# A change to a kernel

A Trainium2 kernel in Tile for eight cores. Each change is traced through the code before it is run; then its result is given, and at the end why.

## The inputs

From the reference program:

~~~python
kernel_name = 'mk_prb_d1_jaxref_r2_d10c29'
_drawn_inputs = setup_float32
def setup_float32(seed: int=0):
    np.random.seed(seed)
    _w = jnp.asarray
    def _L0_attn_setup():
        import jax, jax.numpy as jnp
        import numpy as np
        B, S, D, H = (4, 1024, 512, 16)
        HD = D // H
        key = jax.random.key(0)
        ks = jax.random.split(key, 5)
        s = 1.0 / np.sqrt(D)
        return {'x': jax.random.normal(ks[0], (B, S, D), dtype=jnp.float32), 'W_attn': jax.random.normal(ks[1], (D, 3 * D), dtype=jnp.float32) * s, 'b_attn': jnp.zeros((3 * D,), dtype=jnp.float32), 'W_proj': jax.random.normal(ks[2], (D, D), dtype=jnp.float32) * s, 'b_proj': jnp.zeros((D,), dtype=jnp.float32)}
    _L0_attn_in = _L0_attn_setup()
    def _L0_ffn_setup():
        import jax, jax.numpy as jnp
        import numpy as np
        BLOCK = 16
        _GRID = jnp.array([0.0, 0.5, 1.0, 1.5, 2.0, 3.0, 4.0, 6.0], dtype=jnp.float32)
        _MID = jnp.array([0.25, 0.75, 1.25, 1.75, 2.5, 3.5, 5.0], dtype=jnp.float32)
        def fp4_quant_dequant(x):
            shape = x.shape
            xb = x.reshape(shape[:-1] + (shape[-1] // BLOCK, BLOCK))
            scale = jnp.max(jnp.abs(xb), axis=-1, keepdims=True) / 6.0
            scale = jnp.maximum(scale, jnp.float32(1e-12))
            xn = xb / scale
            idx = jnp.searchsorted(_MID, jnp.abs(xn))
            q = _GRID[idx] * jnp.sign(xn) * scale
            return q.reshape(shape)
        def fp4_linear(x, w):
            xq = fp4_quant_dequant(x)
            wq = fp4_quant_dequant(w)
            return jnp.einsum('bsk,nk->bsn', xq, wq)
        key = jax.random.key(0)
        k1, k2, k3, k4 = jax.random.split(key, 4)
        H, I = (512, 1408)
        x = jax.random.normal(k1, (4, 2048, H), dtype=jnp.float32)
        w_gate = jax.random.normal(k2, (I, H), dtype=jnp.float32) * 0.02
        w_up = jax.random.normal(k3, (I, H), dtype=jnp.float32) * 0.02
        w_down = jax.random.normal(k4, (H, I), dtype=jnp.float32) * 0.02
        return {'x': x, 'w_gate': w_gate, 'w_up': w_up, 'w_down': w_down}
    _L0_ffn_in = _L0_ffn_setup()
    _d = {'L0_attn_x': _L0_attn_in['x'], 'L0_attn_W_attn': _L0_attn_in['W_attn'], 'L0_attn_b_attn': _L0_attn_in['b_attn'], 'L0_attn_W_proj': _L0_attn_in['W_proj'], 'L0_attn_b_proj': _L0_attn_in['b_proj'], 'L0_ffn_w_gate': _L0_ffn_in['w_gate'], 'L0_ffn_w_up': _L0_ffn_in['w_up'], 'L0_ffn_w_down': _L0_ffn_in['w_down']}
    _x0 = _d['L0_attn_x']
    _d['L0_attn_x'] = jax.random.normal(jax.random.fold_in(jax.random.key(0), 1), (8, 1024, 512), dtype=_x0.dtype)
    del _x0
    return _d
def setup_float32(seed=0):
    import zlib
    import numpy as np
    out = dict(_drawn_inputs(seed))
    spreads = {'L0_attn_b_attn': (0.0, 0.1), 'L0_attn_b_proj': (0.0, 0.1)}
    factors = {}
    for name, (base, spread) in spreads.items():
        noise = np.random.default_rng([zlib.crc32(name.encode()), seed]).standard_normal(out[name].shape)
        drawn = base * np.exp(spread * noise) if base else spread * noise
        out[name] = jnp.asarray(drawn.astype(out[name].dtype))
    for name, factor in factors.items():
        out[name] = (out[name] * factor).astype(out[name].dtype)
    return out
def setup_inputs():
    return {k: jnp.asarray(v).astype(jnp.bfloat16) for k, v in setup_float32(0).items()}
~~~

## The kernel

This version passes the check below.

~~~python
from contextlib import ExitStack
import concourse.bass as bass
from concourse import mybir
from concourse.masks import make_identity
BF = mybir.dt.bfloat16
F = mybir.dt.float32
I16 = mybir.dt.int16
I32 = mybir.dt.int32
A = mybir.AluOpType
ACT = mybir.ActivationFunctionType
X = mybir.AxisListType.X
S, D, H, HD, I = 1024, 512, 16, 32, 1408
NT = S // 128
SCALE = HD ** -0.5
SAFE = 110000.0
RG = [list(range(8))]
def input_shard_spec():
    mesh = ("core_a", "core_b", "hbm")
    return {
        "L0_attn_x": (mesh, None, None),
        "L0_ffn_w_gate": (mesh, None),
        "L0_ffn_w_up": (mesh, None),
        "L0_ffn_w_down": (mesh, None),
    }
def quant_chain(nc, pool, src, dst, G, B, tag, floor=1e-12, off=False):
    N = G * 16 * B
    def v4(t, n=16):
        return t[:, : G * n * B].rearrange("p (g e b) -> p g e b", g=G, b=B)
    t0 = pool.tile([128, N], BF, name=f"q0{tag}")
    t1 = pool.tile([128, N], BF, name=f"q1{tag}")
    t2 = pool.tile([128, N], BF, name=f"q2{tag}")
    mm = pool.tile([128, N // 2], BF, name=f"q3{tag}")
    sc = pool.tile([128, G * B], BF, name=f"q4{tag}")
    rf = pool.tile([128, G * B], BF, name=f"q5{tag}")
    a = v4(t0)
    nc.vector.tensor_scalar(t0[:].bitcast(I16), src.bitcast(I16), 0x7FFF, None, op0=A.bitwise_and)
    yield
    m = v4(mm, 8)
    nc.vector.tensor_tensor(m, a[:, :, 0:8, :], a[:, :, 8:16, :], op=A.max)
    yield
    nc.vector.tensor_tensor(m[:, :, 0:4, :], m[:, :, 0:4, :], m[:, :, 4:8, :], op=A.max)
    nc.vector.tensor_tensor(m[:, :, 0:2, :], m[:, :, 0:2, :], m[:, :, 2:4, :], op=A.max)
    yield
    nc.vector.tensor_tensor(m[:, :, 0:1, :], m[:, :, 0:1, :], m[:, :, 1:2, :], op=A.max)
    s3 = sc[:].rearrange("p (g b) -> p g b", g=G)
    nc.vector.tensor_scalar(s3, m[:, :, 0, :], 1.0 / 6.0, floor, op0=A.mult, op1=A.max)
    with nc.allow_low_precision(reason="block scale reciprocal, rounded to bf16"):
        nc.vector.reciprocal(rf[:], sc[:])
    yield
    sb = s3[:, :, None, :].to_broadcast([128, G, 16, B])
    rb = rf[:].rearrange("p (g b) -> p g b", g=G)[:, :, None, :].to_broadcast([128, G, 16, B])
    srcv = src.rearrange("p (g e b) -> p g e b", g=G, b=B)
    nc.vector.tensor_tensor(v4(t1), srcv, rb, op=A.mult)
    yield
    nc.vector.tensor_scalar(t0[:].bitcast(I16), t1[:].bitcast(I16), 0x7F80, None, op0=A.bitwise_and)
    nc.vector.tensor_scalar(t0[:], t0[:], 1.0, 96.0, op0=A.max, op1=A.mult)
    yield
    nc.vector.tensor_tensor(t2[:], t1[:], t0[:], op=A.add)
    yield
    nc.vector.tensor_tensor(t2[:], t2[:], t0[:], op=A.subtract)
    yield
    eng = nc.gpsimd if off else nc.vector
    eng.tensor_tensor(dst.rearrange("p (g e b) -> p g e b", g=G, b=B), v4(t2), sb, op=A.mult)
    yield
def drain(gen):
    for _ in gen:
        pass
def kernel(tc, ins, outs):
    body(tc, ins, outs, force_slow=False)
def body(tc, ins, outs, force_slow):
    nc = tc.nc
    out = outs[0]
    x = ins["L0_attn_x"]
    es = ExitStack()
    with es:
        sb = es.enter_context(tc.sbuf_pool(name="sb", bufs=1))
        wallg = sb.tile([128, 8, 1408], BF, name="wallg")
        walld = sb.tile([128, 8, 704], BF, name="walld")
        xt = sb.tile([128, NT, 512], BF, name="xt")
        wpt = sb.tile([128, 4, 512], BF, name="wpt")
        xqT = sb.tile([128, 4, S], BF, name="xqT")
        qk = sb.tile([128, 8, S], BF, name="qk")
        vv = sb.tile([128, NT, H, 33], BF, name="vv")
        xc = sb.tile([128, NT, 512], F, name="xc")
        xn = sb.tile([128, NT, 512], BF, name="xn")
        sendg = sb.tile([128, 1408], BF, name="sendg")
        sendd = sb.tile([128, 704], BF, name="sendd")
        cb = sb.tile([128, 512], F, name="cb")
        flag = sb.tile([1, 1], I32, name="flag")
        ident = sb.tile([128, 128], BF, name="ident")
        dags = [nc.dram_tensor(f"ag{t}", [8, 128, 512], BF) for t in range(NT)]
        cc = es.enter_context(
            tc.collective(replica_groups=RG, shared_outs=[wallg[:], walld[:]] + [d[:] for d in dags], sems=NT + 2)
        )
        def tp(pool, dst, src, t0, t1, eng):
            for t in range(t0, t1, 2):
                pt = pool.tile([128, 4, 256], BF, name="pt")
                for u in range(2):
                    for kc in range(4):
                        nc.tensor.transpose(
                            pt[:, kc, 128 * u : 128 * u + 128], src[:, t + u, 128 * kc : 128 * kc + 128], ident[:]
                        )
                if eng is nc.scalar:
                    nc.scalar.copy(dst[:, :, 128 * t : 128 * t + 256], pt[:])
                else:
                    nc.vector.tensor_copy(dst[:, :, 128 * t : 128 * t + 256], pt[:])
        with tc.sbuf_pool(name="pa", bufs=1) as pa, tc.psum_pool(name="ppa", bufs=3) as ppa:
            gu = pa.tile([128, 3, 512], BF, name="gu")
            wd = pa.tile([128, 704], BF, name="wd")
            wat = pa.tile([128, 4, 1536], BF, name="wat")
            brow = pa.tile([12, 128], BF, name="brow")
            bprow = pa.tile([1, 512], BF, name="bprow")
            nc.gpsimd.memset(gu[64:128, 2, :], 0.0)
            xr = x[:, :, :].rearrange("o (t p) d -> p (o t) d", p=128)
            wg, wu = ins["L0_ffn_w_gate"], ins["L0_ffn_w_up"]
            wdn = ins["L0_ffn_w_down"]
            nc.sync.dma_start(out=xt[:, 0:2, :], in_=xr[:, 0:2, :])
            nc.scalar.dma_start(out=xt[:, 2:4, :], in_=xr[:, 2:4, :])
            nc.sync.dma_start(out=gu[:, 0, :], in_=wg[0:128, :])
            nc.scalar.dma_start(out=gu[48:128, 1, :], in_=wu[0:80, :])
            nc.sync.dma_start(out=gu[0:48, 1, :], in_=wg[128:176, :])
            nc.scalar.dma_start(out=gu[0:96, 2, :], in_=wu[80:176, :])
            nc.sync.dma_start(out=xt[:, 4:8, :], in_=xr[:, 4:8, :])
            nc.sync.dma_start(out=wd[0:64, :], in_=wdn[:, 0:704])
            nc.sync.dma_start(out=wd[64:128, :], in_=wdn[:, 704:1408])
            wsrc = ins["L0_attn_W_attn"][:, :].rearrange("(b kc el) n -> el b kc n", kc=4, el=4)
            for el in range(4):
                nc.sync.dma_start(out=wat[32 * el : 32 * el + 32, :, :], in_=wsrc[el])
            nc.sync.dma_start(out=brow[:], in_=ins["L0_attn_b_attn"][:].rearrange("(c p) -> c p", p=128))
            nc.sync.dma_start(out=bprow[:], in_=ins["L0_attn_b_proj"][:].rearrange("(o n) -> o n", o=1))
            nc.sync.dma_start(out=wpt[:], in_=ins["L0_attn_W_proj"][:, :].rearrange("(k p) n -> p k n", p=128))
            make_identity(nc, ident[:])
            mhalf = pa.tile([128, NT], F, name="mhalf")
            nc.gpsimd.memset(mhalf[:], -0.5)
            ones = pa.tile([1, 128], BF, name="ones")
            nc.gpsimd.memset(ones[:], 1.0)
            blk = pa.tile([128, 4], BF, name="blk")
            nc.gpsimd.memset(blk[:], 0.0)
            for h in range(4):
                nc.gpsimd.memset(blk[32 * h : 32 * h + 32, h : h + 1], 1.0)
            st = pa.tile([128, NT, 6], F, name="st")
            ag = pa.tile([128, NT, 2], F, name="ag")
            rs = pa.tile([128, NT], F, name="rs")
            nb = pa.tile([128, NT], F, name="nb")
            xnT = pa.tile([128, 4, S], BF, name="xnT")
            def stats(t0, t1):
                for t in range(t0, t1):
                    nc.vector.bn_stats(st[:, t, :], xt[:, t, :])
                    nc.vector.bn_aggr(ag[:, t, :], st[:, t, :])
                nc.vector.tensor_scalar(rs[:, t0:t1], ag[:, t0:t1, 1], 1e-5, None, op0=A.add)
                nc.gpsimd.tensor_tensor(rs[:, t0:t1], rs[:, t0:t1], mhalf[:, t0:t1], op=A.pow)
                nc.vector.scalar_tensor_tensor(
                    nb[:, t0:t1], ag[:, t0:t1, 0], -1.0, rs[:, t0:t1], op0=A.mult, op1=A.mult
                )
            def apply(t, eng):
                o = xn[:, t, :].rearrange("p (e b) -> p b e", e=16)
                i = xt[:, t, :].rearrange("p (b e) -> p b e", e=16)
                if eng is nc.scalar:
                    nc.scalar.activation(o, i, ACT.Identity, scale=rs[:, t : t + 1], bias=nb[:, t : t + 1])
                else:
                    nc.vector.tensor_scalar(o, i, rs[:, t : t + 1], nb[:, t : t + 1], op0=A.mult, op1=A.add)
            bps = ppa.tile([128, 12], BF, name="pt")
            nc.tensor.transpose(bps[:], brow[:], ident[0:12, 0:12])
            bcol = pa.tile([128, 8], F, name="bcol")
            bvb = pa.tile([128, 4, 128], BF, name="bvb")
            wp = pa.tile([128, 2240], BF, name="wp")
            wq = pa.tile([128, 2240], BF, name="wq")
            stats(0, 4)
            for t in range(4):
                apply(t, nc.vector if t % 2 else nc.scalar)
            tp(ppa, xnT, xn, 0, 2, nc.scalar)
            tp(ppa, xnT, xn, 2, 4, nc.vector)
            nc.vector.tensor_copy(bcol[:], bps[:, 0:8])
            for k in range(3):
                nc.scalar.copy(
                    wp[:, 512 * k : 512 * k + 512].rearrange("p (e b) -> p b e", e=16),
                    gu[:, k, :].rearrange("p (b e) -> p b e", e=16),
                )
            nq = ppa.tile([128, 256], F, name="nq", bufs=1)
            sqs = [pa.tile([128, S], BF, name=f"sq{c}") for c in range(8)]
            def qk_chunk(c, hf):
                ps = ppa.tile([128, 512], F, name="mm")
                for kc in range(4):
                    nc.tensor.matmul(
                        ps[:],
                        wat[:, kc, 128 * c : 128 * c + 128],
                        xnT[:, kc, 512 * hf : 512 * hf + 512],
                        start=kc == 0,
                        stop=kc == 3,
                    )
                cs = slice(512 * hf, 512 * hf + 512)
                nc.scalar.activation(qk[:, c, cs], ps[:], ACT.Identity, bias=bcol[:, c : c + 1])
                nc.gpsimd.tensor_tensor(sqs[c][:, cs], qk[:, c, cs], qk[:, c, cs], op=A.mult)
            def norms(c, hf):
                for t in range(4 * hf, 4 * hf + 4):
                    j = 32 * c + 4 * t
                    nc.tensor.matmul(
                        nq[:, j : j + 4],
                        sqs[c][:, 128 * t : 128 * t + 128],
                        blk[:],
                        start=(c == 0 and t == 0),
                        stop=True,
                        skip_group_check=True,
                    )
            def v_tile(t):
                ps = ppa.tile([128, 512], F, name="mm")
                for kc in range(4):
                    nc.tensor.matmul(
                        ps[:],
                        xnT[:, kc, 128 * t : 128 * t + 128],
                        wat[:, kc, 1024:1536],
                        start=kc == 0,
                        stop=kc == 3,
                    )
                nc.scalar.copy(vv[:, t, :, 0:32], ps[:].rearrange("p (h d) -> p h d", d=32))
                nc.gpsimd.memset(vv[:, t, :, 32:33], 1.0)
            stats(4, 8)
            for c in range(4):
                qk_chunk(c, 0)
            for t in range(4, 8):
                apply(t, nc.vector)
            for c in range(4, 8):
                qk_chunk(c, 0)
            tp(ppa, xnT, xn, 4, 8, nc.vector)
            drain(quant_chain(nc, pa, wp[:, 0:1536], wq[:, 0:1536], 3, 32, "w"))
            nc.scalar.copy(
                wp[:, 1536:2240].rearrange("p (e b) -> p b e", e=16),
                wd[:].rearrange("p (b e) -> p b e", e=16),
            )
            for c in range(0, 4):
                qk_chunk(c, 1)
                norms(c, 0)
            for kp in range(2):
                pt = ppa.tile([128, 1024], BF, name="pt")
                for kk in range(2):
                    kc = 2 * kp + kk
                    for k in range(3):
                        n = 128 if k < 2 else 96
                        nc.tensor.transpose(
                            pt[:, 352 * kk + 128 * k : 352 * kk + 128 * k + n],
                            wq[0:n, 512 * k + 128 * kc : 512 * k + 128 * kc + 128],
                            ident[0:n, 0:n],
                        )
                nc.vector.tensor_copy(
                    sendg[:, 704 * kp : 704 * kp + 704].rearrange("p (k e b) -> p k e b", k=4, b=11),
                    pt[:, 0:704].rearrange("p (k b e) -> p k e b", k=4, b=11),
                )
            inc = cc.remote_dma_broadcast_einops(
                wallg[:], sendg[:], remote_sem=cc.sems[NT], repeat="R p f -> S p R f"
            )
            cc.wait_inc(cc.sems[NT], inc, acquire=[wallg[:]])
            for c in range(4, 8):
                qk_chunk(c, 1)
                norms(c, 0)
            drain(quant_chain(nc, pa, wp[:, 1536:2240], wq[:, 1536:2240], 1, 44, "d"))
            for t in range(4):
                v_tile(t)
                norms(2 * t, 1)
                norms(2 * t + 1, 1)
            pt = ppa.tile([128, 1024], BF, name="pt")
            dq = wq[:, 1536:2240]
            for c in range(5):
                nc.tensor.transpose(pt[:, 64 * c : 64 * c + 64], dq[0:64, 128 * c : 128 * c + 128], ident[0:64, 0:64])
            nc.tensor.transpose(pt[0:64, 320:384], dq[0:64, 640:704], ident[0:64, 0:64])
            pt2 = ppa.tile([128, 1024], BF, name="pt")
            nc.tensor.transpose(pt2[64:128, 0:64], dq[64:128, 0:64], ident[64:128, 64:128])
            for c in range(5):
                o = 64 + 128 * c
                nc.tensor.transpose(
                    pt2[:, 64 * c + 64 : 64 * c + 128], dq[64:128, o : o + 128], ident[64:128, 64:128]
                )
            for dst, src in (
                (sendd[:, 0:320], pt[:, 0:320]),
                (sendd[0:64, 320:384], pt[0:64, 320:384]),
                (sendd[64:128, 320:384], pt2[64:128, 0:64]),
                (sendd[:, 384:704], pt2[:, 64:384]),
            ):
                nc.vector.tensor_scalar(dst, src, 0.5, None, op0=A.mult)
            inc = cc.remote_dma_broadcast_einops(
                walld[:], sendd[:], remote_sem=cc.sems[NT + 1], repeat="R p f -> S p R f"
            )
            cc.wait_inc(cc.sems[NT + 1], inc, acquire=[walld[:]])
            xq = pa.tile([128, 4, 512], BF, name="xq")
            qx = quant_chain(
                nc, pa, xn[:, 0:4, :].rearrange("p t d -> p (t d)"), xq[:].rearrange("p t d -> p (t d)"), 4, 32, "x"
            )
            next(qx)
            nc.vector.tensor_copy(bvb[:], bps[:, 8:12, None].to_broadcast([128, 4, 128]))
            for t in range(4, 8):
                v_tile(t)
            m2 = pa.tile([128, 2], BF, name="m2")
            nc.vector.tensor_reduce(m2[:], nq[:].rearrange("p (a n) -> p a n", a=2), axis=X, op=A.max)
            mt = ppa.tile([1, 256], F, name="mm")
            nc.tensor.matmul(mt[:, 0:128], m2[:, 0:1], ident[:], start=True, stop=True)
            nc.tensor.matmul(mt[:, 128:256], m2[:, 1:2], ident[:], start=False, stop=True, skip_group_check=True)
            mx = pa.tile([1, 2], F, name="mx")
            nc.vector.tensor_reduce(mx[:], mt[:].rearrange("p (a n) -> p a n", a=2), axis=X, op=A.max)
            pr = pa.tile([1, 1], F, name="pr")
            nc.vector.tensor_tensor(pr[:], mx[:, 0:1], mx[:, 1:2], op=A.mult)
            nc.vector.tensor_scalar(flag[:], pr[:], -1.0 if force_slow else SAFE, None, op0=A.is_le)
            cbp = ppa.tile([128, 512], F, name="mm")
            for c in range(4):
                nc.tensor.matmul(cbp[:], bvb[:, c, :], wpt[:, c, :], start=c == 0, stop=False)
            nc.tensor.matmul(cbp[:], ones[:], bprow[:], start=False, stop=True)
            nc.vector.tensor_copy(cb[:], cbp[:])
            for t in range(NT):
                nc.gpsimd.tensor_tensor(xc[:, t, :], xt[:, t, :], cb[:], op=A.add)
            drain(qx)
            tp(ppa, xqT, xq, 0, 2, nc.scalar)
            tp(ppa, xqT, xq, 2, 4, nc.scalar)
        safe = nc.values_load(flag[0:1, 0:1], min_val=0, max_val=1)
        with tc.If(safe == 0):
            with tc.sbuf_pool(name="psl", bufs=2) as sl, tc.psum_pool(name="pps", bufs=1) as pps:
                for qt in range(NT):
                    ys = sl.tile([128, 512], BF, name="ys")
                    K = 128 * (qt + 1)
                    for h in range(H):
                        c, r = h // 4, 32 * (h % 4)
                        sp = pps.tile([128, 1024], F, name="sp")
                        for k0 in range(0, K, 512):
                            k1 = min(K, k0 + 512)
                            nc.tensor.matmul(
                                sp[:, k0:k1],
                                qk[r : r + 32, c, 128 * qt : 128 * qt + 128],
                                qk[r : r + 32, 4 + c, k0:k1],
                                start=True,
                                stop=True,
                            )
                        ss = sl.tile([128, 1024], F, name="ss")
                        nc.vector.tensor_copy(ss[:, 0:K], sp[:, 0:K])
                        nc.gpsimd.affine_select(
                            ss[:, K - 128 : K], ss[:, K - 128 : K], pattern=[[-1, 128]], compare_op=A.is_ge,
                            fill=-1e38, base=0, channel_multiplier=1,
                        )
                        nm = sl.tile([128, 1], F, name="nm")
                        nc.vector.tensor_reduce(nm[:], ss[:, 0:K], axis=X, op=A.max)
                        nc.vector.tensor_scalar(nm[:], nm[:], -SCALE, None, op0=A.mult)
                        pb = sl.tile([128, 1024], BF, name="pb")
                        ls = sl.tile([128, 1], F, name="ls")
                        nc.scalar.activation(
                            pb[:, 0:K], ss[:, 0:K], ACT.Exp, bias=nm[:], scale=SCALE, accum_out=ls[:]
                        )
                        ptp = pps.tile([128, 1024], BF, name="ptp")
                        for k in range(qt + 1):
                            nc.tensor.transpose(
                                ptp[:, 128 * k : 128 * k + 128], pb[:, 128 * k : 128 * k + 128], ident[:]
                            )
                        pts = sl.tile([128, 1024], BF, name="pts")
                        nc.vector.tensor_copy(pts[:, 0:K], ptp[:, 0:K])
                        yp = pps.tile([128, 32], F, name="yp")
                        for k in range(qt + 1):
                            nc.tensor.matmul(
                                yp[:], pts[:, 128 * k : 128 * k + 128], vv[:, k, h, 0:32], start=k == 0, stop=k == qt
                            )
                        nc.vector.reciprocal(ls[:], ls[:])
                        nc.vector.tensor_scalar(ys[:, 32 * h : 32 * h + 32], yp[:], ls[:], None, op0=A.mult)
                    ytp = pps.tile([128, 512], BF, name="ytp")
                    for kc in range(4):
                        nc.tensor.transpose(
                            ytp[:, 128 * kc : 128 * kc + 128], ys[:, 128 * kc : 128 * kc + 128], ident[:]
                        )
                    yts = sl.tile([128, 512], BF, name="yts")
                    nc.vector.tensor_copy(yts[:], ytp[:])
                    op = pps.tile([128, 512], F, name="op")
                    for kc in range(4):
                        nc.tensor.matmul(
                            op[:], yts[:, 128 * kc : 128 * kc + 128], wpt[:, kc, :], start=kc == 0, stop=kc == 3
                        )
                    nc.vector.tensor_tensor(xc[:, qt, :], xc[:, qt, :], op[:], op=A.add)
                nc.vector.memset(qk[:, 0:4, :], 0.0)
                nc.vector.memset(vv[:, :, :, 0:32], 0.0)
        pb2 = es.enter_context(tc.sbuf_pool(name="pb2", bufs=2))
        pp = es.enter_context(tc.psum_pool(name="pp", bufs=1))
        pid = nc.sync.partition_id()
        ys = {}
        hTs = {}
        hbs = {}
        y_ready = set()
        def attention(tiles):
            t0, nt = tiles[0], len(tiles)
            q0, W = 128 * t0, 128 * nt
            nk = t0 + nt
            ya = pb2.tile([128, nt, 512], BF, name=f"ya{t0}", bufs=1)
            for j, t in enumerate(tiles):
                ys[t] = ya[:, j, :]
            steps = [(c, k) for c in range(4) for k in range(nk)]
            live = {}
            av = None
            LAG = 2
            for i in range(len(steps) + LAG):
                if i < len(steps):
                    c, k = steps[i]
                    lo = max(0, 128 * k - q0)
                    sp = pp.tile([128, 4, 512], F, name="sp")
                    for u in range(4):
                        nc.tensor.matmul(
                            sp[:, u, lo:W],
                            qk[32 * u : 32 * u + 32, 4 + c, 128 * k : 128 * k + 128],
                            qk[32 * u : 32 * u + 32, c, q0 + lo : q0 + W],
                            start=True,
                            stop=True,
                        )
                    pe = pb2.tile([128, 4, 384], BF, name="pe", bufs=4)
                    for u in (0, 2):
                        nc.scalar.activation(
                            pe[:, u : u + 2, lo:W], sp[:, u : u + 2, lo:W], ACT.Exp, scale=SCALE
                        )
                    if 128 * k >= q0:
                        nc.gpsimd.affine_select(
                            pe[:, :, lo : lo + 128], pe[:, :, lo : lo + 128], pattern=[[0, 4], [1, 128]],
                            compare_op=A.is_ge, fill=0.0, base=0, channel_multiplier=-1,
                        )
                    live[i] = pe
                if i >= LAG:
                    c, k = steps[i - LAG]
                    pe = live.pop(i - LAG)
                    if k == 0:
                        av = pp.tile([128, 3, 4, 33], F, name="av")
                    for j in range(max(0, k - t0), nt):
                        for u in range(4):
                            nc.tensor.matmul(
                                av[:, j, u, :],
                                pe[:, u, 128 * j : 128 * j + 128],
                                vv[:, k, 4 * c + u, :],
                                start=(k == 0 and j == 0 and u == 0),
                                stop=True,
                                skip_group_check=True,
                            )
                    if k == nk - 1:
                        rl = pb2.tile([128, 3, 4], F, name="rl")
                        nc.vector.reciprocal(rl[:, 0:nt, :], av[:, 0:nt, :, 32])
                        nc.vector.tensor_tensor(
                            ya[:, :, 128 * c : 128 * c + 128].rearrange("p t (u d) -> p t u d", u=4),
                            av[:, 0:nt, :, 0:32],
                            rl[:, 0:nt, :, None].to_broadcast([128, nt, 4, 32]),
                            op=A.mult,
                        )
                        if c == 3:
                            y_ready.update(tiles)
                yield
        def gate_up(t):
            hb = pb2.tile([128, 1408], BF, name="hb")
            hbs[t] = hb
            hv = hb[:].rearrange("p (f e b) -> p f e b", f=2, e=16)
            for g in range(4):
                gp = pp.tile([128, 352], F, name="gp")
                up = pp.tile([128, 352], F, name="up")
                for dst, o in ((gp, 0), (up, 176)):
                    for kc in range(4):
                        nc.tensor.matmul(
                            dst[:].rearrange("p (r n) -> p r n", r=2),
                            xqT[:, kc, 128 * t : 128 * t + 128],
                            wallg[:, 2 * g : 2 * g + 2, 352 * kc + o : 352 * kc + o + 176],
                            start=kc == 0,
                            stop=kc == 3,
                        )
                    if o == 0:
                        th = pb2.tile([128, 352], BF, name="th")
                        nc.scalar.activation(th[:], gp[:], ACT.Tanh, scale=0.5)
                        h1 = pb2.tile([128, 352], BF, name="h1")
                        nc.vector.scalar_tensor_tensor(h1[:], th[:], 1.0, gp[:], op0=A.add, op1=A.mult)
                        yield
                bo = 22 * (g % 2)
                nc.vector.tensor_tensor(
                    hv[:, g // 2, :, bo : bo + 22].rearrange("p e (r b) -> p e r b", r=2),
                    h1[:].rearrange("p (r e b) -> p e r b", r=2, e=16),
                    up[:].rearrange("p (r e b) -> p e r b", r=2, e=16),
                    op=A.mult,
                )
                yield
        def down(t, po, last):
            for c in range(11):
                nc.tensor.matmul(
                    po[:].rearrange("p (r n) -> p r n", r=8),
                    hTs[t][:, c, :],
                    walld[:, :, 64 * c : 64 * c + 64],
                    start=c == 0,
                    stop=last and c == 10,
                )
                if c % 3 == 2:
                    yield
        def send_out(t, po):
            ot = pb2.tile([128, 512], BF, name="ot", bufs=4)
            nc.vector.tensor_tensor(ot[:], po[:], xc[:, t, :], op=A.add)
            d = dags[t]
            sem = cc.sems[t]
            inc = cc.remote_dma_broadcast_einops(d[:], ot[:], remote_sem=sem, repeat="R p f -> S R p f")
            cc.wait_inc(sem, inc, acquire=[d[:]])
            with tc.If(pid == 0):
                nc.sync.dma_start(out=out[:, 128 * t : 128 * t + 128, :], in_=d[:])
        def y_transposed(t):
            pt = pp.tile([128, 4, 128], BF, name="ms")
            for kc in range(4):
                nc.tensor.transpose(pt[:, kc, :], ys[t][:, 128 * kc : 128 * kc + 128], ident[:])
            yT = pb2.tile([128, 4, 128], BF, name="yT")
            nc.vector.tensor_copy(yT[:], pt[:])
            return yT
        def project(po, yT, first):
            for kc in range(4):
                nc.tensor.matmul(po[:], yT[:, kc, :], wpt[:, kc, :], start=first and kc == 0, stop=kc == 3)
        early = []
        def ffn_rest(t):
            hq = pb2.tile([128, 1408], BF, name="hq")
            yield from quant_chain(nc, pb2, hbs[t][:], hq[:], 2, 44, "h", floor=2e-12)
            hT = pb2.tile([128, 11, 128], BF, name="hT")
            for c0, c1 in ((0, 6), (6, 11)):
                pt = pp.tile([128, 6, 128], BF, name="ms")
                for c in range(c0, c1):
                    nc.tensor.transpose(pt[:, c - c0, :], hq[:, 128 * c : 128 * c + 128], ident[:])
                nc.vector.tensor_copy(hT[:, c0:c1, :], pt[:, 0 : c1 - c0, :])
                yield
            hTs[t] = hT
            combined = t >= 4
            while combined and t not in y_ready:
                yield "blocked"
            if combined:
                yT = y_transposed(t)
                yield
            po = pp.tile([128, 512], F, name="ms")
            yield from down(t, po, not combined)
            if combined:
                project(po, yT, False)
                yield
                send_out(t, po)
            else:
                nc.vector.tensor_tensor(xc[:, t, :], xc[:, t, :], po[:], op=A.add)
                early.append(t)
            yield
        def second_half():
            xq = pb2.tile([128, 4, 512], BF, name="xq2", bufs=1)
            yield from quant_chain(
                nc, pb2, xn[:, 4:8, :].rearrange("p t d -> p (t d)"), xq[:].rearrange("p t d -> p (t d)"), 4, 32, "y"
            )
            for t in range(4, 8, 2):
                pt = pp.tile([128, 4, 256], BF, name="ms")
                for u in range(2):
                    for kc in range(4):
                        nc.tensor.transpose(
                            pt[:, kc, 128 * u : 128 * u + 128], xq[:, t - 4 + u, 128 * kc : 128 * kc + 128], ident[:]
                        )
                nc.vector.tensor_copy(xqT[:, :, 128 * t : 128 * t + 256], pt[:])
                yield
        def finish(t):
            yT = y_transposed(t)
            yield
            po = pp.tile([128, 512], F, name="ms")
            project(po, yT, True)
            yield
            send_out(t, po)
            yield
        def chain(*gens):
            for g in gens:
                yield from g()
        order = [0, 1, 2, 3, 5, 6, 7, 4]
        fa = chain(*[(lambda t=t: gate_up(t)) for t in order])
        fb = chain(
            lambda: ffn_rest(0),
            second_half,
            *[(lambda t=t: ffn_rest(t)) for t in order[1:]],
            lambda: finish(2),
            lambda: finish(3),
        )
        att = chain(lambda: attention([5, 6, 7]), lambda: attention([2, 3, 4]), lambda: attention([0, 1]))
        n_att = 34 + 22 + 10
        n_fa = 64
        n_fb = 4 * 16 + 4 * 17 + 12 + 6
        lead = 9
        da = db = 0
        for i in range(n_att):
            next(att, None)
            a_goal = min(n_fa, lead + (n_fa * (i + 1)) // (n_att - 14))
            while da < a_goal:
                next(fa, None)
                da += 1
            b_goal = min(n_fb, (n_fb * max(0, i - 2)) // (n_att - 6))
            while db < b_goal:
                r = next(fb, "end")
                if r in ("end", "blocked"):
                    break
                db += 1
        drain(fa)
        drain(fb)
        drain(finish(0))
        drain(finish(1))
~~~

## The check

Each version is built for the chip and then run in the instruction-level simulator with its race detector on. The run must end, and the outputs must be finite and agree with the reference within bounds. A version can fail by a data race, a semaphore race, a deadlock, NaN or inf, wrong values, a read of memory that it has not written, or a refusal by the build. The simulator fills memory that was never written with NaN and refuses most reads of bytes that still belong to an earlier tile. Tile gives a tile its slot at its first write; tiles of one tag take their slots in the order in which the code first writes them, while other ready work may be reordered; a deadlock over slots is found when the kernel is built.

## Change 1, to the kernel above

~~~diff
--- before.py
+++ after.py
@@ -104,31 +104,46 @@
                     nc.scalar.copy(dst[:, :, 128 * t : 128 * t + 256], pt[:])
                 else:
                     nc.vector.tensor_copy(dst[:, :, 128 * t : 128 * t + 256], pt[:])
-        with tc.sbuf_pool(name="pa", bufs=1) as pa, tc.psum_pool(name="ppa", bufs=3) as ppa:
+        with (
+            tc.manual_schedule(
+                engines={
+                    mybir.EngineType.PE,
+                    mybir.EngineType.Activation,
+                    mybir.EngineType.DVE,
+                    mybir.EngineType.Pool,
+                    mybir.EngineType.SP,
+                }
+            ),
+            tc.sbuf_pool(name="pa", bufs=1) as pa,
+            tc.psum_pool(name="ppa", bufs=3) as ppa,
+        ):
             gu = pa.tile([128, 3, 512], BF, name="gu")
             wd = pa.tile([128, 704], BF, name="wd")
             wat = pa.tile([128, 4, 1536], BF, name="wat")
             brow = pa.tile([12, 128], BF, name="brow")
             bprow = pa.tile([1, 512], BF, name="bprow")
-            nc.gpsimd.memset(gu[64:128, 2, :], 0.0)
+            nc.vector.memset(gu[64:128, 2, :], 0.0)
             xr = x[:, :, :].rearrange("o (t p) d -> p (o t) d", p=128)
             wg, wu = ins["L0_ffn_w_gate"], ins["L0_ffn_w_up"]
             wdn = ins["L0_ffn_w_down"]
+            wsrc = ins["L0_attn_W_attn"][:, :].rearrange("(b kc el) n -> el b kc n", kc=4, el=4)
             nc.sync.dma_start(out=xt[:, 0:2, :], in_=xr[:, 0:2, :])
             nc.scalar.dma_start(out=xt[:, 2:4, :], in_=xr[:, 2:4, :])
+            for el in range(4):
+                eng = nc.scalar if el == 1 else nc.sync
+                eng.dma_start(out=wat[32 * el : 32 * el + 32, :, 0:1024], in_=wsrc[el][:, :, 0:1024])
+            nc.sync.dma_start(out=brow[:], in_=ins["L0_attn_b_attn"][:].rearrange("(c p) -> c p", p=128))
+            nc.sync.dma_start(out=xt[:, 4:8, :], in_=xr[:, 4:8, :])
             nc.sync.dma_start(out=gu[:, 0, :], in_=wg[0:128, :])
-            nc.scalar.dma_start(out=gu[48:128, 1, :], in_=wu[0:80, :])
+            nc.sync.dma_start(out=gu[48:128, 1, :], in_=wu[0:80, :])
             nc.sync.dma_start(out=gu[0:48, 1, :], in_=wg[128:176, :])
-            nc.scalar.dma_start(out=gu[0:96, 2, :], in_=wu[80:176, :])
-            nc.sync.dma_start(out=xt[:, 4:8, :], in_=xr[:, 4:8, :])
+            nc.sync.dma_start(out=gu[0:96, 2, :], in_=wu[80:176, :])
+            for el in range(4):
+                nc.sync.dma_start(out=wat[32 * el : 32 * el + 32, :, 1024:1536], in_=wsrc[el][:, :, 1024:1536])
             nc.sync.dma_start(out=wd[0:64, :], in_=wdn[:, 0:704])
             nc.sync.dma_start(out=wd[64:128, :], in_=wdn[:, 704:1408])
-            wsrc = ins["L0_attn_W_attn"][:, :].rearrange("(b kc el) n -> el b kc n", kc=4, el=4)
-            for el in range(4):
-                nc.sync.dma_start(out=wat[32 * el : 32 * el + 32, :, :], in_=wsrc[el])
-            nc.sync.dma_start(out=brow[:], in_=ins["L0_attn_b_attn"][:].rearrange("(c p) -> c p", p=128))
+            nc.sync.dma_start(out=wpt[:], in_=ins["L0_attn_W_proj"][:, :].rearrange("(k p) n -> p k n", p=128))
             nc.sync.dma_start(out=bprow[:], in_=ins["L0_attn_b_proj"][:].rearrange("(o n) -> o n", o=1))
-            nc.sync.dma_start(out=wpt[:], in_=ins["L0_attn_W_proj"][:, :].rearrange("(k p) n -> p k n", p=128))
             make_identity(nc, ident[:])
             mhalf = pa.tile([128, NT], F, name="mhalf")
             nc.gpsimd.memset(mhalf[:], -0.5)
@@ -138,6 +153,9 @@
             nc.gpsimd.memset(blk[:], 0.0)
             for h in range(4):
                 nc.gpsimd.memset(blk[32 * h : 32 * h + 32, h : h + 1], 1.0)
+            nc.gpsimd.memset(vv[:, :, :, 32:33], 1.0)
+            warm = pa.tile([128, 512], BF, name="warm")
+            nc.vector.memset(warm[:], 0.0)
             st = pa.tile([128, NT, 6], F, name="st")
             ag = pa.tile([128, NT, 2], F, name="ag")
             rs = pa.tile([128, NT], F, name="rs")
@@ -149,6 +167,7 @@
                     nc.vector.bn_aggr(ag[:, t, :], st[:, t, :])
                 nc.vector.tensor_scalar(rs[:, t0:t1], ag[:, t0:t1, 1], 1e-5, None, op0=A.add)
                 nc.gpsimd.tensor_tensor(rs[:, t0:t1], rs[:, t0:t1], mhalf[:, t0:t1], op=A.pow)
+            def offset(t0, t1):
                 nc.vector.scalar_tensor_tensor(
                     nb[:, t0:t1], ag[:, t0:t1, 0], -1.0, rs[:, t0:t1], op0=A.mult, op1=A.mult
                 )
@@ -159,23 +178,13 @@
                     nc.scalar.activation(o, i, ACT.Identity, scale=rs[:, t : t + 1], bias=nb[:, t : t + 1])
                 else:
                     nc.vector.tensor_scalar(o, i, rs[:, t : t + 1], nb[:, t : t + 1], op0=A.mult, op1=A.add)
-            bps = ppa.tile([128, 12], BF, name="pt")
-            nc.tensor.transpose(bps[:], brow[:], ident[0:12, 0:12])
             bcol = pa.tile([128, 8], F, name="bcol")
             bvb = pa.tile([128, 4, 128], BF, name="bvb")
             wp = pa.tile([128, 2240], BF, name="wp")
             wq = pa.tile([128, 2240], BF, name="wq")
-            stats(0, 4)
-            for t in range(4):
-                apply(t, nc.vector if t % 2 else nc.scalar)
-            tp(ppa, xnT, xn, 0, 2, nc.scalar)
-            tp(ppa, xnT, xn, 2, 4, nc.vector)
-            nc.vector.tensor_copy(bcol[:], bps[:, 0:8])
-            for k in range(3):
-                nc.scalar.copy(
-                    wp[:, 512 * k : 512 * k + 512].rearrange("p (e b) -> p b e", e=16),
-                    gu[:, k, :].rearrange("p (b e) -> p b e", e=16),
-                )
+            for _ in range(10):
+                ps = ppa.tile([128, 512], F, name="mm")
+                nc.tensor.matmul(ps[:], warm[:, 0:128], warm[:], start=True, stop=True)
             nq = ppa.tile([128, 256], F, name="nq", bufs=1)
             sqs = [pa.tile([128, S], BF, name=f"sq{c}") for c in range(8)]
             def qk_chunk(c, hf):
@@ -213,21 +222,51 @@
                         stop=kc == 3,
                     )
                 nc.scalar.copy(vv[:, t, :, 0:32], ps[:].rearrange("p (h d) -> p h d", d=32))
-                nc.gpsimd.memset(vv[:, t, :, 32:33], 1.0)
+            def wcopy(k):
+                nc.scalar.copy(
+                    wp[:, 512 * k : 512 * k + 512].rearrange("p (e b) -> p b e", e=16),
+                    gu[:, k, :].rearrange("p (b e) -> p b e", e=16),
+                )
+            def steps(gen, n):
+                for _ in range(n):
+                    next(gen, None)
+            stats(0, 4)
+            offset(0, 4)
+            for t in range(4):
+                apply(t, nc.vector if t % 2 else nc.scalar)
+            tp(ppa, xnT, xn, 0, 2, nc.scalar)
+            tp(ppa, xnT, xn, 2, 4, nc.vector)
+            bps = ppa.tile([128, 12], BF, name="bps", bufs=1)
+            nc.tensor.transpose(bps[:], brow[:], ident[0:12, 0:12])
+            nc.vector.tensor_copy(bcol[:], bps[:, 0:8])
+            nc.vector.tensor_copy(bvb[:], bps[:, 8:12, None].to_broadcast([128, 4, 128]))
+            for c in range(3):
+                qk_chunk(c, 0)
             stats(4, 8)
-            for c in range(4):
-                qk_chunk(c, 0)
+            qk_chunk(3, 0)
+            wcopy(0)
+            qk_chunk(4, 0)
+            wcopy(1)
+            wcopy(2)
+            offset(4, 8)
             for t in range(4, 8):
                 apply(t, nc.vector)
-            for c in range(4, 8):
-                qk_chunk(c, 0)
-            tp(ppa, xnT, xn, 4, 8, nc.vector)
-            drain(quant_chain(nc, pa, wp[:, 0:1536], wq[:, 0:1536], 3, 32, "w"))
+            qk_chunk(5, 0)
+            qw = quant_chain(nc, pa, wp[:, 0:1536], wq[:, 0:1536], 3, 32, "w")
+            qd = quant_chain(nc, pa, wp[:, 1536:2240], wq[:, 1536:2240], 1, 44, "d")
+            steps(qw, 2)
+            qk_chunk(6, 0)
+            tp(ppa, xnT, xn, 4, 6, nc.scalar)
+            qk_chunk(7, 0)
+            tp(ppa, xnT, xn, 6, 8, nc.vector)
+            drain(qw)
+            qk_chunk(0, 1)
+            norms(0, 0)
             nc.scalar.copy(
                 wp[:, 1536:2240].rearrange("p (e b) -> p b e", e=16),
                 wd[:].rearrange("p (b e) -> p b e", e=16),
             )
-            for c in range(0, 4):
+            for c in range(1, 6):
                 qk_chunk(c, 1)
                 norms(c, 0)
             for kp in range(2):
@@ -245,18 +284,32 @@
                     sendg[:, 704 * kp : 704 * kp + 704].rearrange("p (k e b) -> p k e b", k=4, b=11),
                     pt[:, 0:704].rearrange("p (k b e) -> p k e b", k=4, b=11),
                 )
+            qk_chunk(6, 1)
+            norms(6, 0)
             inc = cc.remote_dma_broadcast_einops(
                 wallg[:], sendg[:], remote_sem=cc.sems[NT], repeat="R p f -> S p R f"
             )
             cc.wait_inc(cc.sems[NT], inc, acquire=[wallg[:]])
-            for c in range(4, 8):
-                qk_chunk(c, 1)
-                norms(c, 0)
-            drain(quant_chain(nc, pa, wp[:, 1536:2240], wq[:, 1536:2240], 1, 44, "d"))
-            for t in range(4):
+            qk_chunk(7, 1)
+            norms(7, 0)
+            steps(qd, 5)
+            for t in range(3):
                 v_tile(t)
-                norms(2 * t, 1)
-                norms(2 * t + 1, 1)
+                for c in range(3 * t, min(8, 3 * t + 3)):
+                    norms(c, 1)
+            m2 = pa.tile([128, 2], BF, name="m2")
+            nc.vector.tensor_reduce(m2[:], nq[:].rearrange("p (a n) -> p a n", a=2), axis=X, op=A.max)
+            mt = ppa.tile([1, 256], F, name="mm")
+            nc.tensor.matmul(mt[:, 0:128], m2[:, 0:1], ident[:], start=True, stop=True)
+            nc.tensor.matmul(mt[:, 128:256], m2[:, 1:2], ident[:], start=False, stop=True, skip_group_check=True)
+            mx = pa.tile([1, 2], F, name="mx")
+            nc.vector.tensor_reduce(mx[:], mt[:].rearrange("p (a n) -> p a n", a=2), axis=X, op=A.max)
+            pr = pa.tile([1, 1], F, name="pr")
+            nc.vector.tensor_tensor(pr[:], mx[:, 0:1], mx[:, 1:2], op=A.mult)
+            nc.vector.tensor_scalar(flag[:], pr[:], -1.0 if force_slow else SAFE, None, op0=A.is_le)
+            v_tile(3)
+            drain(qd)
+            v_tile(4)
             pt = ppa.tile([128, 1024], BF, name="pt")
             dq = wq[:, 1536:2240]
             for c in range(5):
@@ -280,34 +333,23 @@
                 walld[:], sendd[:], remote_sem=cc.sems[NT + 1], repeat="R p f -> S p R f"
             )
             cc.wait_inc(cc.sems[NT + 1], inc, acquire=[walld[:]])
-            xq = pa.tile([128, 4, 512], BF, name="xq")
-            qx = quant_chain(
-                nc, pa, xn[:, 0:4, :].rearrange("p t d -> p (t d)"), xq[:].rearrange("p t d -> p (t d)"), 4, 32, "x"
-            )
-            next(qx)
-            nc.vector.tensor_copy(bvb[:], bps[:, 8:12, None].to_broadcast([128, 4, 128]))
-            for t in range(4, 8):
-                v_tile(t)
-            m2 = pa.tile([128, 2], BF, name="m2")
-            nc.vector.tensor_reduce(m2[:], nq[:].rearrange("p (a n) -> p a n", a=2), axis=X, op=A.max)
-            mt = ppa.tile([1, 256], F, name="mm")
-            nc.tensor.matmul(mt[:, 0:128], m2[:, 0:1], ident[:], start=True, stop=True)
-            nc.tensor.matmul(mt[:, 128:256], m2[:, 1:2], ident[:], start=False, stop=True, skip_group_check=True)
-            mx = pa.tile([1, 2], F, name="mx")
-            nc.vector.tensor_reduce(mx[:], mt[:].rearrange("p (a n) -> p a n", a=2), axis=X, op=A.max)
-            pr = pa.tile([1, 1], F, name="pr")
-            nc.vector.tensor_tensor(pr[:], mx[:, 0:1], mx[:, 1:2], op=A.mult)
-            nc.vector.tensor_scalar(flag[:], pr[:], -1.0 if force_slow else SAFE, None, op0=A.is_le)
             cbp = ppa.tile([128, 512], F, name="mm")
             for c in range(4):
                 nc.tensor.matmul(cbp[:], bvb[:, c, :], wpt[:, c, :], start=c == 0, stop=False)
             nc.tensor.matmul(cbp[:], ones[:], bprow[:], start=False, stop=True)
+            xq = pa.tile([128, 2, 512], BF, name="xq")
+            drain(
+                quant_chain(
+                    nc, pa, xn[:, 0:2, :].rearrange("p t d -> p (t d)"), xq[:].rearrange("p t d -> p (t d)"),
+                    2, 32, "x",
+                )
+            )
             nc.vector.tensor_copy(cb[:], cbp[:])
-            for t in range(NT):
-                nc.gpsimd.tensor_tensor(xc[:, t, :], xt[:, t, :], cb[:], op=A.add)
-            drain(qx)
+            for t in range(5, 8):
+                v_tile(t)
             tp(ppa, xqT, xq, 0, 2, nc.scalar)
-            tp(ppa, xqT, xq, 2, 4, nc.scalar)
+        for t in range(NT):
+            nc.gpsimd.tensor_tensor(xc[:, t, :], xt[:, t, :], cb[:], op=A.add)
         safe = nc.values_load(flag[0:1, 0:1], min_val=0, max_val=1)
         with tc.If(safe == 0):
             with tc.sbuf_pool(name="psl", bufs=2) as sl, tc.psum_pool(name="pps", bufs=1) as pps:
@@ -376,6 +418,7 @@
         hTs = {}
         hbs = {}
         y_ready = set()
+        xq_ready = {0, 1}
         def attention(tiles):
             t0, nt = tiles[0], len(tiles)
             q0, W = 128 * t0, 128 * nt
@@ -439,6 +482,8 @@
                             y_ready.update(tiles)
                 yield
         def gate_up(t):
+            while t not in xq_ready:
+                yield "blocked"
             hb = pb2.tile([128, 1408], BF, name="hb")
             hbs[t] = hb
             hv = hb[:].rearrange("p (f e b) -> p f e b", f=2, e=16)
@@ -526,20 +571,21 @@
                 nc.vector.tensor_tensor(xc[:, t, :], xc[:, t, :], po[:], op=A.add)
                 early.append(t)
             yield
-        def second_half():
-            xq = pb2.tile([128, 4, 512], BF, name="xq2", bufs=1)
+        def quant_x(t):
+            xq = pb2.tile([128, 2, 512], BF, name="xq2")
             yield from quant_chain(
-                nc, pb2, xn[:, 4:8, :].rearrange("p t d -> p (t d)"), xq[:].rearrange("p t d -> p (t d)"), 4, 32, "y"
+                nc, pb2, xn[:, t : t + 2, :].rearrange("p t d -> p (t d)"), xq[:].rearrange("p t d -> p (t d)"),
+                2, 32, "y",
             )
-            for t in range(4, 8, 2):
-                pt = pp.tile([128, 4, 256], BF, name="ms")
-                for u in range(2):
-                    for kc in range(4):
-                        nc.tensor.transpose(
-                            pt[:, kc, 128 * u : 128 * u + 128], xq[:, t - 4 + u, 128 * kc : 128 * kc + 128], ident[:]
-                        )
-                nc.vector.tensor_copy(xqT[:, :, 128 * t : 128 * t + 256], pt[:])
-                yield
+            pt = pp.tile([128, 4, 256], BF, name="ms")
+            for u in range(2):
+                for kc in range(4):
+                    nc.tensor.transpose(
+                        pt[:, kc, 128 * u : 128 * u + 128], xq[:, u, 128 * kc : 128 * kc + 128], ident[:]
+                    )
+            nc.vector.tensor_copy(xqT[:, :, 128 * t : 128 * t + 256], pt[:])
+            xq_ready.update((t, t + 1))
+            yield
         def finish(t):
             yT = y_transposed(t)
             yield
@@ -554,23 +600,28 @@
         order = [0, 1, 2, 3, 5, 6, 7, 4]
         fa = chain(*[(lambda t=t: gate_up(t)) for t in order])
         fb = chain(
+            lambda: quant_x(2),
             lambda: ffn_rest(0),
-            second_half,
-            *[(lambda t=t: ffn_rest(t)) for t in order[1:]],
+            lambda: ffn_rest(1),
+            lambda: quant_x(4),
+            lambda: ffn_rest(2),
+            lambda: quant_x(6),
+            *[(lambda t=t: ffn_rest(t)) for t in order[3:]],
             lambda: finish(2),
             lambda: finish(3),
         )
         att = chain(lambda: attention([5, 6, 7]), lambda: attention([2, 3, 4]), lambda: attention([0, 1]))
         n_att = 34 + 22 + 10
         n_fa = 64
-        n_fb = 4 * 16 + 4 * 17 + 12 + 6
+        n_fb = 4 * 16 + 4 * 17 + 33 + 6
         lead = 9
         da = db = 0
         for i in range(n_att):
             next(att, None)
             a_goal = min(n_fa, lead + (n_fa * (i + 1)) // (n_att - 14))
             while da < a_goal:
-                next(fa, None)
+                if next(fa, "end") in ("end", "blocked"):
+                    break
                 da += 1
             b_goal = min(n_fb, (n_fb * max(0, i - 2)) // (n_att - 6))
             while db < b_goal:
~~~

### Trace

1. The hunks, in order.
 - `manual_schedule` over five engines around phase A.
 - The `gu` memset moves to the vector engine; input DMAs are reordered and `wat` is split at column 1024.
 - The `vv` ones column is set once; `warm` is new.
 - `offset` is split from `stats`.
 - `bps` gets its own PSUM tag; ten warm matmuls use tag `mm`.
 - qk chunks, weight chains, norms, the flag and v tiles are reordered.
 - `xq` shrinks to two tiles; the `xc` adds move behind the pools.
 - `xq_ready`, `quant_x` and new loop counts are added.

2. PSUM in phase A. `mm` is 512 fp32 = 2 KiB, three banks; `pt` is at most 1024 bf16 = 2 KiB, three banks; `nq` has `bufs=1`, one bank; `bps` one. That is 3+3+1+1 = 8 of 8. Later, `sp` takes 4, and `av`, `gp`, `up` and `ms` one each: 8, unchanged. SBUF: `warm` adds 1 KiB, `xq` drops 2 KiB, the x chain halves; the second-phase chain tag "y" halves, and `xq2` is 2 x 2 KiB against one of 4 KiB. Net shrink.

3. Loads. Is `gu` fully written before `wcopy(2)`? The vector memset covers partitions 64–127 of slice 2, then the DMA fills 0–95; the overlap 64–95 is a write after write between tracked accesses of one tile. Slice 1 gets 48–127 from `wu` and 0–47 from `wg`. The four `el` DMAs write columns 0:1024, four more write 1024:1536; qk reads stop at 128*7+128 = 1024 and `v_tile` reads 1024:1536. All bytes have a writer. The memset is an SBUF write, legal for VectorE.

4. With issue order fixed, can an engine wait on a slot whose release sits behind it? `warm` is written before its matmuls, and those `mm` tiles have no reader, so each frees after its matmul. Each `qk_chunk` tile is read by its own activation in the same call. `mt` is read by `mx` before `v_tile(3)`. `cbp` is held across the x chain, but its copy to `cb` is traced before `v_tile(5)`. `pt` and `pt2` live together, two of three slots. Every wait points at earlier code, so no cycle appears.

5. Statistics. `stats(4, 8)` issues the pow on GpSimd, and `offset(4, 8)` precedes `apply` of 4–7; `nb` is written before it is read. `bps` is transposed after `make_identity` and the `brow` load; `bcol` and `bvb` are copied before `qk_chunk(0, 0)` and the `cbp` matmuls.

6. Coverage of chunks. Half 0: c = 0,1,2, then 3, 4, 5, 6, 7. Half 1: 0, then 1–5, 6, 7. Half 1 reads `xnT` 512:1024, written by `tp` 4–6 and 6–8, both before `qk_chunk(0, 1)`. Norms half 0 run for c 0–7. Norms half 1 run over `range(3 * t, min(8, 3 * t + 3))`: 0–2, 3–5, 6–7. All 256 columns of `nq` are written before `m2`.

7. The accumulate bits of `nq`. `start=(c == 0 and t == 0)` is true only in `norms(0, 0)` at t=0, still the first write to that bank. The Trainium skill's PSUM page states that such a matmul clears the bank's bits and that later ones without it overwrite where the bit is clear. Each column group is written once, so no stale sum arises.

8. Weight chains. Is `qd` started before its source exists? The generator is created early but runs nothing until `steps(qd, 5)`, which follows the copy into `wp[:, 1536:2240]`. `wq[:, 0:1536]` is complete at `drain(qw)`, ahead of the `sendg` transposes. `drain(qd)` precedes the `dq` transposes. The helper `steps` and the list `steps` inside `attention` have separate scopes.

9. Collectives. Each core sends `sendg`, then reaches `cc.wait_inc(cc.sems[NT], inc, acquire=[wallg[:]])`; the send of `sendd` follows. If the wait held an in-order queue, every peer would still have sent its gate part before its own wait, with nothing needed from later code. Semaphores and increments keep one use each. The engine that carries the wait is not printed.

10. Second phase: can `ffn_rest(t)` be traced before its `hb` exists? A `quant_chain` has 9 yields, so `quant_x` has 10, early `ffn_rest` 9+2+3+1 = 15, combined 17. The constants 16 and 33 overstate 15 and 30; the total is 164 against `n_fb` 171, and "end" breaks. So fb nexts are: `quant_x(2)` 1–10, ffn0 11–25, ffn1 26–40, `quant_x(4)` 41–50, ffn2 51–65, `quant_x(6)` 66–75, ffn3 76–90, ffn5 91–107, ffn6 108–124, ffn7 125–141, ffn4 142–158, finishes 159–164.

11. Goals by hand. At i=0, `a_goal` = 9+1 = 10; at i=5 it is 16, so gate_up 0 and 1 are done. At i=6 `a_goal` is 17, gate_up(2) is blocked (fb had 8), then fb reaches 11 and adds {2, 3}. At i=7 fa reaches 18. At i=20 fb reaches 51, so {4, 5} are ready, and fa stands at 32, with hb 2 complete (24). At i=29 fb reaches 76, so {6, 7} are ready; fa stands at 40, and i=30 takes it to 47. ffn5 starts at i=34 needing 40; ffn6 at i=40 needing 48, goal 59; ffn7 at i=46 needing 56, goal 64; ffn4 at i=52 needing 64. Each source is traced first. `drain(fa)` meets no endless block.

12. Slots of `hb` (two). gate_up(2) writes the third at i=7, while ffn0 reads hb 0 last at fb next 15, i=8. Does this lock? That read needs only `q` tiles of tag "h", whose first users they are; manual order has ended, so ready work may pass. Generally, fb depends on earlier fb, on gate_up of its own tile and on attention; gate_up depends on the fb of two tiles back and on earlier `quant_x`. There is no cycle, and `ms` is used by fb and the finishes only.

13. Outputs. `xc` is written in full after `cb` and before the conditional block and the adds. Attention has 34+22+10 steps; y of 2–4 is complete at i=55, ahead of finish(2). `vv` column 32 is set once and never overwritten, since the copies stop at 32.

14. Weighing: no fault was met. The riskiest new access is the read of `xqT` in `gate_up`, closed by `while t not in xq_ready` with the update after the copy; next is the fixed order over the collective waits, whose engine is unseen. The forecast is a pass.

Verdict before the run: it passes the check (chance of passing: 80 in 100).

### Result

The version passed the check.

## Why change 1 passed

A near version read memory that it had not written, or went out of bounds:

~~~text
concourse.bass_interp.WorkerFailure: Worker process crashed during simulation: 2 (exit code 1), 3 (exit code 1), 4 (exit code 1), 5 (exit code 1), 6 (exit code 1), 7 (exit code 1), 8 (exit code 1)
Worker 2 raised RuntimeError: Attempt to read data for sbuf tensor xqT_101 (id: 10) accessed memory that's uninitialized
(The other workers' errors are in this exception's `raised`, and on stderr.)
~~~

From that version to this one:

~~~diff
--- before.py
+++ after.py
@@ -419,4 +419,5 @@
         hbs = {}
         y_ready = set()
+        xq_ready = {0, 1}
         def attention(tiles):
             t0, nt = tiles[0], len(tiles)
@@ -482,4 +483,6 @@
                 yield
         def gate_up(t):
+            while t not in xq_ready:
+                yield "blocked"
             hb = pb2.tile([128, 1408], BF, name="hb")
             hbs[t] = hb
@@ -582,4 +585,5 @@
                     )
             nc.vector.tensor_copy(xqT[:, :, 128 * t : 128 * t + 256], pt[:])
+            xq_ready.update((t, t + 1))
             yield
         def finish(t):
@@ -597,9 +601,9 @@
         fa = chain(*[(lambda t=t: gate_up(t)) for t in order])
         fb = chain(
+            lambda: quant_x(2),
             lambda: ffn_rest(0),
-            lambda: quant_x(2),
             lambda: ffn_rest(1),
+            lambda: quant_x(4),
             lambda: ffn_rest(2),
-            lambda: quant_x(4),
             lambda: quant_x(6),
             *[(lambda t=t: ffn_rest(t)) for t in order[3:]],
@@ -617,5 +621,6 @@
             a_goal = min(n_fa, lead + (n_fa * (i + 1)) // (n_att - 14))
             while da < a_goal:
-                next(fa, None)
+                if next(fa, "end") in ("end", "blocked"):
+                    break
                 da += 1
             b_goal = min(n_fb, (n_fb * max(0, i - 2)) // (n_att - 6))
~~~

The likeliest place to break was `gate_up` reading `xqT` columns that no earlier traced instruction had written. Phase A now fills only tiles 0 and 1 (`tp(ppa, xqT, xq, 0, 2, nc.scalar)`); the rest come from `quant_x`, interleaved by hand with `gate_up`. Tile derives dependencies from the order in which the code traces accesses, so a read traced before its write is not made to wait for it.

`gate_up` takes 8 nexts per tile, so the 17th next of `fa` starts tile 2. At i=6 `a_goal` is 9 + 8 = 17, while `fb` has made only 8 nexts, and `quant_x(2)` needs 10. The line `while t not in xq_ready` yields "blocked", and the loop breaks without counting it. Later at i=6 `fb` reaches 11, the copy into `xqT` has been traced and `xq_ready.update((t, t + 1))` has run; `gate_up(2)` proceeds at i=7.

The near version has neither guard nor set, and it runs `ffn_rest(0)` ahead of `quant_x(2)`, so tile 2's matmuls were traced at i=6 on unwritten columns 256 to 383. Its message names `xqT_101` as uninitialized; the reader is not named, but the matmul in `gate_up` is the only instruction in the printed code that reads `xqT`. The new order of `fb` alone would not have repaired it, since `quant_x(2)` ends at the 10th next and only 8 come before that read. The rule is the code's trace order together with the checker's refusal to read unwritten memory.

On a chip. No chip run of this version is shown, and a pass in the simulator leaves that open.

The trace in hindsight. The forecast was right. Step 11 decided it: its counts hold on recount (8 `fb` nexts before i=6, 11 after; 51 at i=20; 76 at i=29), and step 14 names `while t not in xq_ready` as the closing line, the one whose absence failed in the near version. Step 9 left open the engine carrying the collective wait. In fact `cc.wait_inc` by default executes nothing and holds no engine; later accesses of the `acquire=` buffers wait for the count. That closes the doubt repeated in step 14. The build's success also settles step 12's slot question for `hb`, which rested on ready work being allowed to pass.

To carry over. When a producer is split into pieces interleaved by hand-counted generators, count the nexts at which each consumer first reads and each piece is written, and check that a guard keeps the read from being traced before the write.
